# A change to a kernel

A Trainium2 kernel in raw Bass. Each change is traced through the code before it is run; then its result is given, and at the end why.

## The inputs

From the reference program:

~~~python
kernel_name = 'mk_seq_preln_d1_jaxref_r8_515cb0'
~~~

The reference program's inputs, by name, type and shape:

~~~text
L0_attn_x: float32 [8, 512, 256]
L0_attn_Wq: float32 [256, 256]
L0_attn_bq: float32 [256]
L0_attn_Wk: float32 [64, 256]
L0_attn_bk: float32 [64]
L0_attn_Wv: float32 [64, 256]
L0_attn_bv: float32 [64]
L0_attn_Wo: float32 [256, 256]
L0_attn_bo: float32 [256]
L0_ffn_gate_w: float32 [64, 256]
L0_ffn_gu_w: float32 [64, 128, 256]
L0_ffn_dp_w: float32 [64, 256, 64]
L0_ffn_sh_gate_w: float32 [64, 256]
L0_ffn_sh_up_w: float32 [64, 256]
L0_ffn_sh_down_w: float32 [256, 64]
L0_ffn_sh_gate1_w: float32 [1, 256]
~~~

## The kernel

This version passes the check below. Parts that the changes do not touch are left out, as marked.

~~~python
from contextlib import ExitStack
import numpy as np
import concourse.bass as bass
from concourse import mybir
F32 = mybir.dt.float32
F32R = mybir.dt.float32r
BF16 = mybir.dt.bfloat16
I32 = mybir.dt.int32
U32 = mybir.dt.uint32
ALU = mybir.AluOpType
ACT = mybir.ActivationFunctionType
AX = mybir.AxisListType
P = 128
BATCH, SEQ, D = 8, 512, 256
HEADS, KV_HEADS, HEAD_D = 16, 4, 16
KV_D = KV_HEADS * HEAD_D
QK_D = D + KV_D
QKV_D = D + 2 * KV_D
PAIRS_OF_HEADS = HEADS // 2
TILES = SEQ // P
TOKENS = BATCH * SEQ
ALL_TILES = TOKENS // P
KC = D // P
EXPERTS, INNER, TOP = 64, 64, 8
GU = 2 * INNER
SHARED = 2 * INNER + 1
ROUTED = TOKENS * TOP
BLOCKS = ROUTED // P + EXPERTS
ROW = D + 2 * TOP
C_IDX, C_DST = D, D + TOP
EPS = 1e-5
MASKED = -1e30
SKIP = 65536.0
C_IDENT, C_MASK1, C_MASK2, C_TRI, C_PIDX = 0, P, 2 * P, 3 * P, 4 * P
C_COS = 5 * P
C_SIN = C_COS + TILES * 8
C_NSIN = C_SIN + TILES * 8
C_BQKV = C_NSIN + TILES * 8
C_BO = C_BQKV + QKV_D
C_BLK = C_BO + D
C_DSTC = C_BLK + BLOCKS
C_DIGIT = C_DSTC + ALL_TILES * TOP
C_END = C_DIGIT + 4
def held(value):
    return max(value, 0) if isinstance(value, int) else value
def build(nc, x, const, wqkv, wo, wroute, wgu, wdp, wshd, out):
    rows_d = nc.dram_tensor("rows_d", (BLOCKS * P, ROW), F32, kind="Internal").ap()
    res_d = nc.dram_tensor("res_d", (ROUTED, D), F32, kind="Internal").ap()
    x2_d = nc.dram_tensor("x2_d", (TOKENS, D + SHARED), F32, kind="Internal").ap()
    x_v = x.rearrange("b (t p) h -> (b t) p h", p=P)
    x2_v = x2_d.rearrange("(t p) h -> t p h", p=P)
    with ExitStack() as top:
        sem = lambda n: top.enter_context(nc.semaphore(n))
        ksb = lambda n, s, d: top.enter_context(nc.sbuf_tensor(n, s, d))
        cst = ksb("cst", [P, C_END], F32)
        shd_w = ksb("shd_w", [P, D], F32)
        taken = ksb("taken", [EXPERTS, BLOCKS], F32)
        rw_all = ksb("rw_all", [P, ALL_TILES * TOP], F32)
        ident = cst[:, C_IDENT:C_IDENT + P]
        wgu_s = ksb("wgu_s", [P, EXPERTS * KC * GU], F32)
        with nc.sbuf_tensor("wdp_s", [P, EXPERTS * D], F32) as wdp_s:
# ... lines 62 to 66 left out
        with ExitStack() as ctx:
            sb = lambda n, s, d: ctx.enter_context(nc.sbuf_tensor(n, s, d))
            ps = lambda n, s: ctx.enter_context(nc.psum_tensor(n, s, F32))
# ... lines 70 to 73 left out
            def room(*shape):
                at = taken_up[0]
                taken_up[0] += int(np.prod(shape))
                names = "abcd"[:len(shape)]
                return wgu_s[:, at:taken_up[0]].rearrange(
                    f"p ({' '.join(names)}) -> p {' '.join(names)}", **dict(zip(names[1:], shape[1:])))
# ... lines 80 to 157 left out
            BLANKS = 8
            PIECE = BLOCKS // BLANKS
            def blanks_for(b):
                blocks = (b + 1) * SEQ * TOP // P + EXPERTS - 1
                return min(BLANKS, -(-blocks // PIECE))
            UNIT = 5
            SLOTS = PAIRS_OF_HEADS * UNIT
            PRE_AT, PRE_EVERY, PRE_PARTS = 2, 9, 11
            POST_AT, POST_EVERY, POST_PARTS = 11, 7, 8
            SCATTER_AT = 12
            FIRST_EVERY = 5
            def banks(h, par, t):
                first = isinstance(h, int) and h * 2 + par == 0
                return (ps1 if first and t % 2 else psp), (2 if first and t else 1)
# ... lines 172 to 212 left out
            def _(sp):
                for t in range(TILES):
                    sp.dma_start(xin[:, t, :], x_v[t]).then_inc(s_x[t], 16)
                sp.dma_start(cst[:], const).then_inc(s_const, 16)
                sp.dma_start(wqkv_s[:], wqkv).then_inc(s_const, 16)
                sp.dma_start(wo_s[:], wo).then_inc(s_late, 16)
                sp.dma_start(wroute_s[:], wroute).then_inc(s_late, 16)
                sp.dma_start(shd_w[0:INNER, :], wshd).then_inc(s_late, 16)
                def pre(h, par, t, k):
                    tile = (h * 2 + par) * TILES + t
                    if k == -PRE_AT and not (isinstance(h, int) and h * 2 + par == 0):
                        sp.wait_ge(s_xn, held(tile - TILES + 1))
                        sp.dma_start(xin[:, t, :], x_v[bass.ds(tile, 1)].rearrange("a p h -> p (a h)")
                                     ).then_inc(s_x[t], 16)
                def post(h, par, t, k):
                    tile = (h * 2 + par) * TILES + t
                    if k == 0:
                        sp.wait_ge(s_xb, held(tile - 1))
                        sp.dma_start(xr[t % 2][:], x_v[bass.ds(tile, 1)].rearrange("a p h -> p (a h)")
                                     ).then_inc(s_xr[t % 2], 16)
                    if k == 7:
                        sp.wait_ge(s_x2, tile + 1)
                        sp.wait_ge(s_pre, tile + 1)
                        sp.dma_start(x2_v[bass.ds(tile, 1)].rearrange("a p h -> p (a h)"), x2[t % 2][:]
                                     ).then_inc(s_x2out[t % 2], 16)
                program(sp, {"pre": pre, "post": post})
                sp.wait_ge(s_x2out[0], 16 * ALL_TILES // 2)
                sp.wait_ge(s_x2out[1], 16 * ALL_TILES // 2)
            @block.gpsimd
            def _(pool):
# ... lines 243 to 279 left out
                def post(h, par, t, k):
                    tile, u = (h * 2 + par) * TILES + t, t % 2
                    if k == 1:
                        pool.wait_ge(s_xr[u], 16 * ((h * 2 + par) * 2 + t // 2 + 1))
                        pool.wait_ge(s_x2, held(tile - 1))
                        pool.tensor_tensor(xb[u][:], xr[u][:], cst[:, C_BO:C_BO + D], ALU.add).then_inc(s_xb, 1)
                    if k == 2:
                        pool.wait_ge(s_ln2, tile + 1)
                        pool.sem_inc(waits_met)
                        pool.tensor_scalar(rstd2[u][:], mv2[u][:, 1:2], EPS, None, ALU.add).then_inc(s_var2, 1)
                        pool.wait_ge(s_var2, tile + 1)
                        pool.tensor_tensor(rstd2[u][:], rstd2[u][:], minus_half[:], ALU.pow).then_inc(s_rstd2, 1)
                def route(h, par, k):
                    b = h * 2 + par
                    c = lambda k, n=1: col[:, k:k + n]
                    def chained(ins, step):
                        ins.then_inc(s_pool, 1)
                        pool.wait_ge(s_pool, b * STEPS + step)
                        pool.sem_inc(waits_met)
                    STEPS = 12
# ... lines 300 to 338 left out
                def scatter(h, par, n):
                    b = h * 2 + par
                    if n == 0:
                        pool.wait_ge(s_sloti, b + 1)
                        pool.wait_ge(s_rw, b + 1)
                        pool.sem_inc(waits_met)
                        for piece in range(blanks_for(b) if isinstance(b, int) else BLANKS):
                            pool.wait_ge(s_blank[piece], 16)
                    t, k = divmod(n, TOP)
                    pool.indirect_dma_start(
                        rows_d, bass.IndirectOffsetOnAxis(ap=slot_i[par][:, t, k:k + 1], axis=0),
                        pay[par][:, t, :], None).then_inc(s_scat[par], 16)
# ... lines 351 to 354 left out
            def _(pe):
# ... lines 356 to 387 left out
                def scores(h, par, p, bank, at, i, ab):
                    keys = (i + 1) * P
                    pe.matmul(ps1[:, bank, at:at + keys], qT[par][0:96, p, i * P:(i + 1) * P],
                              kT[par][0:96, 2 * (p // 2) + ab, 0:keys], start=True, stop=False)
                    return pe.matmul(ps1[:, bank, at + i * P:at + keys], ident_b[:], mask1[:],
                                     start=False, stop=True)
                def pass1(h, par, p, s):
                    U = (h * 2 + par) * PAIRS_OF_HEADS + p
# ... lines 396 to 415 left out
                def max_up(h, par, p, beside):
                    U = (h * 2 + par) * PAIRS_OF_HEADS + p
                    pe.wait_ge(s_msplit, U + 1)
                    if beside:
                        pe.wait_ge(s_red, 5 * U + 6)
                    for i in range(TILES):
                        last = pe.transpose(ps1[:, 0, i * P:(i + 1) * P].bitcast(F32R), mt[p % 2][:, i, :], ident_r[:])
                    last.then_inc(s_m_ps, 1)
                def scoresT(h, par, p, bank, at, kt, ab):
                    n = SEQ - kt * P
                    pe.matmul(ps2[:, bank, at:at + n], kT[par][:, 2 * (p // 2) + ab, kt * P:(kt + 1) * P],
                              qT[par][:, p, kt * P:SEQ], start=True, stop=False)
                    return pe.matmul(ps2[:, bank, at:at + P], ident_b[:], mask2[:], start=False, stop=True)
                def pass2(h, par, p, s):
                    U = (h * 2 + par) * PAIRS_OF_HEADS + p
# ... lines 431 to 442 left out
                def main(now, one, two, s):
                    if now:
                        pass1(*now, s)
                    if one and s == 1:
                        max_up(*one, now is not None)
                def products(one, two, s):
                    if s < 2 and two:
                        pass2(*two, s + 3)
                    if s >= 2 and one:
                        pass2(*one, s - 2)
                    if s >= 2 and two and two[2] % 2 == 1:
                        for kt in ((0,), (1,), (2, 3))[s - 2]:
                            pv(*two[0:2], two[2] // 2, kt)
# ... lines 456 to 535 left out
            def _(act):
# ... lines 537 to 573 left out
                def exps(h, par, p, s):
                    b = h * 2 + par
                    U = b * PAIRS_OF_HEADS + p
                    if s == 0 and p % 2 == 0:
                        act.wait_ge(s_pv, held(b * KV_HEADS + p // 2 - 1))
                    act.wait_ge(s_s2, 5 * U + s + 1)
                    act.activation(pexp[p % 4][:, s, :], ps2[:, (5 * p + s) % 2, :], ACT.Exp,
                                   scale=HEAD_D ** -0.5).then_inc(s_exp, 1)
                def main(now, one, two, s):
                    if now and isinstance(now[0], int):
                        n, off = divmod(3 * ((now[0] * 2 + now[1]) * SLOTS + now[2] * UNIT + s), SLOTS)
                        if n < BLANKS and off < 3:
                            act.dma_start(blanks[n], blank[:].unsqueeze(1).to_broadcast([P, PIECE, ROW])
                                          ).then_inc(s_blank[n], 16)
                    if s == 1 and one:
                        h, par, p = one
                        act.wait_ge(s_m_ps, (h * 2 + par) * PAIRS_OF_HEADS + p + 1)
                        act.copy(qT[par][96:128, p, :], ps1[96:128, 0, :].bitcast(F32R)).then_inc(s_m, 1)
                    if s == 0 and two and two[2] in (2, 4, 6):
                        take_o(*two[0:2], two[2] // 2 - 1)
                def products(one, two, s):
                    if s < 2 and two:
                        exps(*two, s + 3)
                    if s >= 2 and one:
                        exps(*one, s - 2)
                def take_o(h, par, g):
                    b = h * 2 + par
                    act.wait_ge(s_pv, b * KV_HEADS + g + 1)
                    act.wait_ge(s_o_ps, held(TILES * (b - 1)))
                    act.copy(oT[par][:, g, :], psv[:]).then_inc(s_oT, 1)
# ... lines 604 to 627 left out
                def route(h, par, k):
                    b = h * 2 + par
                    if k == 1:
                        act.wait_ge(s_shift, b + 1)
                        act.activation(etop[:], etop[:], ACT.Exp).then_inc(s_etop, 1)
                    if k == 8:
                        act.wait_ge(s_rank_ps, b + 1)
                        act.copy(thd[:], psq[:, 384:512].rearrange("p (a e) -> p a e", a=2)).then_inc(s_thd, 1)
                program(act, {"pre": pre, "main": main, "products": products, "post": post, "route": route})
            @block.vector
            def _(dve):
# ... lines 639 to 692 left out
                    def largest(tile, bank, at, n, heads):
                        src = ps1[:, bank, at:at + n]
                        if len(heads) == 2:
                            src = src.rearrange("p (a n) -> p a n", a=2)
                        return dve.tensor_reduce(nmax[u][:, tile, heads[0]:heads[-1] + 1], src, AX.X, ALU.max,
                                                 negate=True)
# ... lines 699 to 753 left out
                def route(h, par, k):
# ... lines 755 to 788 left out
                    if k == 10:
# ... lines 790 to 794 left out
                        if isinstance(b, int) and b == BATCH - 1:
                            dve.wait_ge(s_s2, BATCH * SLOTS)
                            dve.memset(wdp_s[INNER:P, :], 0.0).then_inc(e_wdp_zero, 1)
                program(dve, {"pre": pre, "main": main, "post": post, "route": route})
        with ExitStack() as ctx:
            sb = lambda n, s, d: ctx.enter_context(nc.sbuf_tensor(n, s, d))
            ps = lambda n, s: ctx.enter_context(nc.psum_tensor(n, s, F32))
            held_back = sb("held_back", [P, EXPERTS * D], F32)
            PAIRS = BLOCKS // 2
            G, R, Y = 16, 4, 12
            owner = sb("owner", [P, BLOCKS], F32)
            offs = sb("offs", [1, BLOCKS], I32)
            pidx_neg = sb("pidx_neg", [EXPERTS, P], F32)
            xg = sb("xg", [P, G, ROW], F32)
            xT = sb("xT", [P, 2, 2, KC, P], F32)
            inner = sb("inner", [P, 2, 2, P], F32)
            innerT = sb("innerT", [P, 2, 2, P], F32)
            y = sb("y", [P, Y, D], F32)
            hit = sb("hit", [P, G // R, R, TOP], F32)
            picked = sb("picked", [P, G // R, R], F32)
            dst_i = sb("dst_i", [P, G], I32)
            yk = sb("yk", [P, 2, TOP, D], F32)
# ... lines 817 to 819 left out
            sh = sb("sh", [P, 2, INNER], F32)
            shT = sb("shT", [INNER, 2, P], F32)
            acc = sb("acc", [P, 2, D], F32)
            fin = sb("fin", [P, 2, D], F32)
            psA = ps("psA", [P, 2, SEQ])
            psB = ps("psB", [P, 2, SEQ])
            psD = ps("psD", [P, 2, SEQ])
            psC = ps("psC", [P, SEQ])
            psS = ps("psS", [P, SEQ])
            (e_zero, e_neg, e_own_ps, e_own, e_offs, e_a_ps, e_a, e_b_ps, e_sg, e_in, e_c_ps, e_c, e_d_ps, e_d,
             e_hit, e_hits, e_pick, e_dst, c_half, c_gate, c_sh, c_t_ps, c_t, c_y_ps, c_mix) = [sem(n) for n in (
                 "zeros pidx_negated owner_psum owner_ready offsets_ready xgT_psum xgT_ready gu_psum silu_ready "
                 "inner_ready innerT_psum innerT_ready down_psum yrow_ready hit_ready hits_ready picked_ready "
                 "dst_ready shared_tanh shared_gate sh_ready shT_psum shT_ready shared_psum shared_added").split()]
            e_x = [sem(f"xg_in{k}") for k in range(G)]
            e_out = [sem(f"y_out{k}") for k in range(Y)]
            c_in = [sem(f"yk_in{k}") for k in range(2)]
            c_out = [sem(f"fin_out{k}") for k in range(2)]
            c_acc = [sem(f"sum_step{k}") for k in range(2)]
            out_v = out.rearrange("b (t p) h -> (b t) p h", p=P)
            rows_v = rows_d.rearrange("(j p) r -> j p r", p=P)
            res_v = res_d.rearrange("(t p k) h -> t p (k h)", p=P, k=TOP)
            STEPS = PAIRS + 4
            LOADED_BEFORE, SUMMED_AFTER, SUM_STEPS = 20, 9, 4
            def complete(tile):
                return min(BLOCKS, (tile // TILES + 1) * SEQ * TOP // P + EXPERTS - 1)
            def every(tile):
                return 4 if tile // TILES == BATCH - 2 else 8
            def load_turn(tile):
                return complete(tile) + LOADED_BEFORE + every(tile) * (tile % TILES)
            def sum_step(tile):
                return (complete(tile) + every(tile) * (tile % TILES)) // 2 + SUMMED_AFTER
            late_sums = [tile for tile in range(ALL_TILES) if sum_step(tile) + SUM_STEPS >= STEPS]
            def tile_at(step):
                return [(tile, step - sum_step(tile)) for tile in range(ALL_TILES)
                        if tile not in late_sums and 0 <= step - sum_step(tile) < SUM_STEPS]
            block = ctx.enter_context(nc.Block())
            @block.sync
            def _(sp):
                def load_tile(tile):
                    for n in range(Y):
                        written = (complete(tile) - n + Y - 1) // Y
                        sp.wait_ge(e_out[n], 16 * written)
                    if tile >= 2:
                        sp.wait_ge(c_acc[tile % 2], TOP * (tile // 2))
                        sp.wait_ge(c_sh, tile - 1)
                    sp.dma_start(yk[:, tile % 2].rearrange("p k h -> p (k h)"), res_v[tile]).then_inc(c_in[tile % 2], 16)
                    sp.dma_start(xs[:, tile % 2], x2_v[tile]).then_inc(c_in[tile % 2], 16)
                tile = 0
                for j in range(BLOCKS):
                    if j >= G:
                        sp.wait_ge(e_a_ps, (j - G) // 2 + 1)
                        sp.wait_ge(e_pick, (j - G) // R + 1)
                    sp.dma_start(xg[:, j % G, :], rows_v[j]).then_inc(e_x[j % G], 16)
                    while tile < ALL_TILES and load_turn(tile) <= j:
                        load_tile(tile)
                        tile += 1
                while tile < ALL_TILES:
                    load_tile(tile)
                    tile += 1
            @block.vector
            def _(dve):
                dve.tensor_scalar(pidx_neg[:], cst[0:EXPERTS, C_PIDX:C_PIDX + P], -1.0, None,
                                  ALU.mult).then_inc(e_neg, 1)
                dve.wait_ge(e_own_ps, 1)
                dve.tensor_copy(owner[:], psA[:, 0, 0:BLOCKS]).then_inc(e_own, 1)
                dve.wait_ge(e_own, 1)
                dve.tensor_scalar(offs[:], owner[0:1, :], float(D), None, ALU.mult).then_inc(e_offs, 1)
                def pick(q):
                    m, k = q % (G // R), q * R % G
                    for r in range(R):
                        dve.wait_ge(e_x[k + r], 16 * (q * R // G + 1))
                    own = owner[:, q * R:q * R + R].unsqueeze(2).to_broadcast([P, R, TOP])
                    dve.tensor_tensor(hit[:, m], xg[:, k:k + R, C_IDX:C_IDX + TOP], own,
                                      ALU.is_equal).then_inc(e_hit, 1)
                    dve.wait_ge(e_hit, q + 1)
                    dve.tensor_tensor(hit[:, m], xg[:, k:k + R, C_DST:C_DST + TOP], hit[:, m],
                                      ALU.mult).then_inc(e_hits, 1)
                    dve.wait_ge(e_hits, q + 1)
                    dve.tensor_reduce(picked[:, m], hit[:, m], AX.X, ALU.add).then_inc(e_pick, 1)
                def destine(q):
                    k = q * R % G
                    dve.wait_ge(e_pick, q + 1)
                    if q * R >= G:
                        for r in range(R):
                            j = q * R + r - G
                            dve.wait_ge(e_out[j % Y], 16 * (j // Y + 1))
                    dve.tensor_scalar(dst_i[:, k:k + R], picked[:, q % (G // R)], SKIP, None,
                                      ALU.add).then_inc(e_dst, 1)
                def gated(i):
                    dve.wait_ge(e_sg, i + 1)
                    up = psB[:, i % 2, 0:2 * GU].rearrange("p (b u i) -> p b u i", b=2, u=2)[:, :, 1, :]
                    dve.tensor_tensor(inner[:, i % 2, :, 0:INNER], inner[:, i % 2, :, 0:INNER], up, ALU.mult).then_inc(e_in, 1)
                def shared(tile):
                    u = tile % 2
                    dve.wait_ge(c_half, tile + 1)
                    dve.tensor_scalar(half_t[:, u], half_t[:, u], 0.5, 0.5, ALU.mult, ALU.add).then_inc(c_gate, 1)
                    dve.wait_ge(c_gate, tile + 1)
                    if tile >= 2:
                        dve.wait_ge(c_t_ps, tile - 1)
                    dve.scalar_tensor_tensor(out=sh[:, u], in0=act_s[:, u], scalar=half_t[:, u],
                                             in1=xs[:, u, D + INNER + 1:D + SHARED],
                                             op0=ALU.mult, op1=ALU.mult).then_inc(c_sh, 1)
                def add(tile, k):
                    u, last = tile % 2, k == TOP - 1
                    if k == 0:
                        dve.wait_ge(c_in[u], 32 * (tile // 2 + 1))
                    else:
                        dve.wait_ge(c_acc[u], TOP * (tile // 2) + k)
                    if last:
                        dve.wait_ge(c_mix, tile + 1)
                        if tile >= 2:
                            dve.wait_ge(c_out[u], 16 * (tile // 2))
                    at = tile * TOP + k
                    dve.scalar_tensor_tensor(out=(fin if last else acc)[:, u], in0=yk[:, u, k],
                                             scalar=rw_all[:, at:at + 1],
                                             in1=xs[:, u, 0:D] if k == 0 else acc[:, u],
                                             op0=ALU.mult, op1=ALU.add).then_inc(c_acc[u], 1)
                def mix(tile):
                    u = tile % 2
                    dve.wait_ge(c_acc[u], TOP * (tile // 2) + TOP - 1)
                    dve.wait_ge(c_y_ps, tile + 1)
                    dve.tensor_tensor(acc[:, u], psS[:, P:P + D], acc[:, u], ALU.add).then_inc(c_mix, 1)
                pick(0)
                destine(0)
                for i in range(STEPS):
                    if 0 <= i - 1 < PAIRS:
                        gated(i - 1)
                    if i % 2 == 1 and (i + 1) * 2 < BLOCKS:
                        pick((i + 1) // 2)
                        destine((i + 1) // 2)
                    for tile, s in tile_at(i):
                        if s == 0:
                            shared(tile)
                        add(tile, 2 * s)
                        if s == SUM_STEPS - 1:
                            mix(tile)
                        add(tile, 2 * s + 1)
                for tile in late_sums:
                    shared(tile)
                    for k in range(TOP):
                        if k == TOP - 1:
                            mix(tile)
                        add(tile, k)
            @block.scalar
            def _(act):
                act.wait_ge(e_zero, 1)
                def xT_copy(i):
                    act.wait_ge(e_a_ps, i + 1)
                    if i >= 2:
                        act.wait_ge(e_b_ps, i - 1)
                    act.copy(xT[:, i % 2], psA[:, i % 2, :].rearrange("p (b k n) -> p b k n", b=2, k=KC)).then_inc(e_a, 1)
                def silu(i):
                    act.wait_ge(e_b_ps, i + 1)
                    if i >= 2:
                        act.wait_ge(e_c_ps, i - 1)
                    gate = psB[:, i % 2, 0:2 * GU].rearrange("p (b u i) -> p b u i", b=2, u=2)[:, :, 0, :]
                    act.activation(inner[:, i % 2, :, 0:INNER], gate, ACT.Silu).then_inc(e_sg, 1)
                def innerT_copy(i):
                    act.wait_ge(e_c_ps, i + 1)
                    if i >= 2:
                        act.wait_ge(e_d_ps, i - 1)
                    act.copy(innerT[:, i % 2].rearrange("p b n -> p (b n)"), psC[:, 0:2 * P]).then_inc(e_c, 1)
                def y_copy(i):
                    act.wait_ge(e_d_ps, i + 1)
                    for j in (2 * i, 2 * i + 1):
                        if j >= Y:
                            act.wait_ge(e_out[j % Y], 16 * (j // Y))
                    act.copy(y[:, 2 * i % Y:2 * i % Y + 2, :].rearrange("p b h -> p (b h)"), psD[:, i % 2, :]).then_inc(e_d, 1)
                def shared(tile):
                    u = tile % 2
                    act.wait_ge(c_in[u], 32 * (tile // 2 + 1))
                    if tile >= 2:
                        act.wait_ge(c_sh, tile - 1)
                    act.activation(act_s[:, u], xs[:, u, D:D + INNER], ACT.Silu)
                    act.activation(half_t[:, u], xs[:, u, D + INNER:D + INNER + 1], ACT.Tanh, scale=0.5).then_inc(c_half, 1)
                def shT_copy(tile):
                    u = tile % 2
                    act.wait_ge(c_t_ps, tile + 1)
                    if tile >= 2:
                        act.wait_ge(c_y_ps, tile - 1)
                    act.copy(shT[:, u], psS[0:INNER, 0:P]).then_inc(c_t, 1)
                def store(tile):
                    act.wait_ge(c_acc[tile % 2], TOP * (tile // 2 + 1))
                    act.dma_start(out_v[tile], fin[:, tile % 2, :]).then_inc(c_out[tile % 2], 16)
                stored = 0
                for i in range(STEPS):
                    if i < PAIRS:
                        xT_copy(i)
                    if 0 <= i - 1 < PAIRS:
                        silu(i - 1)
                    if 0 <= i - 2 < PAIRS:
                        innerT_copy(i - 2)
                    if 0 <= i - 3 < PAIRS:
                        y_copy(i - 3)
                    for tile, s in tile_at(i):
                        if s == 0:
                            shared(tile)
                        if s == 1:
                            shT_copy(tile)
                    while stored not in late_sums and sum_step(stored) + SUM_STEPS <= i:
                        store(stored)
                        stored += 1
                for tile in late_sums:
# ... lines 1024 to 1031 left out
                for k in range(2):
                    act.wait_ge(c_out[k], 16 * ALL_TILES // 2)
            @block.tensor
            def _(pe):
                pe.wait_ge(e_neg, 1)
                pe.matmul(psA[:, 0, 0:BLOCKS], pidx_neg[:], taken[:], start=True, stop=True).then_inc(e_own_ps, 1)
                pe.wait_ge(e_offs, 1)
                pe.wait_ge(e_w, 16 * 2 * TILES)
# ... lines 1040 to 1042 left out
                def load_offsets(j):
                    _, values = nc.values_load_multi_w_load_instructions(
                        offs[0:1, j:j + 4], engines=(mybir.EngineType.PE,), min_val=0, max_val=(EXPERTS - 1) * D,
                        skip_runtime_bounds_check_because="an owner counts the experts that end before a block, at most 63")
                    for r in range(4):
                        offsets[j + r] = values[r]
                def turn_x(i):
                    if i >= 2:
                        pe.wait_ge(e_a, i - 1)
                    for b in range(2):
                        j = 2 * i + b
                        pe.wait_ge(e_x[j % G], 16 * (j // G + 1))
                        for c in range(KC):
                            last = pe.transpose(psA[:, i % 2, (b * KC + c) * P:(b * KC + c + 1) * P],
                                                xg[:, j % G, c * P:(c + 1) * P], ident)
                    last.then_inc(e_a_ps, 1)
                def gate_up(i):
                    pe.wait_ge(e_a, i + 1)
                    if i >= 2:
                        pe.wait_ge(e_in, i - 1)
                    for b in range(2):
                        off = offsets[2 * i + b]
                        for c in range(KC):
                            last = pe.matmul(psB[:, i % 2, b * GU:(b + 1) * GU], xT[:, i % 2, b, c, :],
                                             wgu_s[:, bass.ds(off + c * GU, GU)], start=(c == 0), stop=(c == KC - 1))
                    last.then_inc(e_b_ps, 1)
                def turn_inner(i):
                    pe.wait_ge(e_in, i + 1)
                    if i >= 1:
                        pe.wait_ge(e_c, i)
                    for b in range(2):
                        last = pe.transpose(psC[:, b * P:(b + 1) * P], inner[:, i % 2, b, :], ident)
                    last.then_inc(e_c_ps, 1)
                def down(i):
                    pe.wait_ge(e_c, i + 1)
                    if i >= 2:
                        pe.wait_ge(e_d, i - 1)
                    for b in range(2):
                        off = offsets[2 * i + b]
                        last = pe.matmul(psD[:, i % 2, b * D:(b + 1) * D], innerT[:, i % 2, b, :],
                                         wdp_s[:, bass.ds(off, D)], start=True, stop=True)
                    last.then_inc(e_d_ps, 1)
                def turn_shared(tile):
                    pe.wait_ge(c_sh, tile + 1)
                    if tile >= 1:
                        pe.wait_ge(c_mix, tile)
                    pe.transpose(psS[0:INNER, 0:P], sh[:, tile % 2, :], ident).then_inc(c_t_ps, 1)
                def down_shared(tile):
                    pe.wait_ge(c_t, tile + 1)
                    pe.matmul(psS[:, P:P + D], shT[:, tile % 2, :], shd_w[0:INNER, :], start=True, stop=True).then_inc(c_y_ps, 1)
                for i in range(STEPS):
                    if i % 2 == 0 and i < PAIRS:
                        load_offsets(2 * i)
                    if i < PAIRS:
                        turn_x(i)
                    if 0 <= i - 1 < PAIRS:
                        gate_up(i - 1)
                    if 0 <= i - 2 < PAIRS:
                        turn_inner(i - 2)
                    if 0 <= i - 3 < PAIRS:
                        down(i - 3)
                    for tile, s in tile_at(i):
                        if s == 1:
                            turn_shared(tile)
                        if s == 2:
                            down_shared(tile)
                for tile in late_sums:
                    turn_shared(tile)
                    down_shared(tile)
            @block.gpsimd
            def _(pool):
                pool.memset(inner[:], 0.0).then_inc(e_zero, 1)
                for j in range(BLOCKS):
                    if j % R == 0:
                        pool.wait_ge(e_dst, j // R + 1)
                    if j % 2 == 0:
                        pool.wait_ge(e_d, j // 2 + 1)
                    pool.indirect_dma_start(
                        res_d, bass.IndirectOffsetOnAxis(ap=dst_i[:, j % G:j % G + 1], axis=0), y[:, j % Y, :], None,
                        bounds_check=ROUTED - 1, oob_is_err=False).then_inc(e_out[j % Y], 16)
                for n in range(Y):
                    pool.wait_ge(e_out[n], 16 * ((BLOCKS - n + Y - 1) // Y))
# ... lines 1125 to 1135 left out
    for at, table in ((C_COS, np.cos(ang)), (C_SIN, np.sin(ang)), (C_NSIN, -np.sin(ang))):
# ... lines 1137 to 1142 left out
def kernel(**inputs):
# ... lines 1144 to 1146 left out
    def rows(w):
        return np.ascontiguousarray(w.T.reshape(KC, P, -1).transpose(1, 0, 2))
# ... lines 1149 to 1165 left out
    for name, v in arrays.items():
        arrays[name] = np.ascontiguousarray(v)
        args.append(nc.dram_tensor(name, v.shape, mybir.dt.from_np(v.dtype), kind="ExternalInput").ap())
    args.append(nc.dram_tensor("out_d", (BATCH, SEQ, D), F32, kind="ExternalOutput").ap())
# ... lines 1170 to 1173 left out
~~~

## The check

Each version is built for the chip and then run in the instruction-level simulator with its race detector on. The run must end, and the outputs must be finite and agree with the reference within bounds. A version can fail by a data race, a semaphore race, a deadlock, NaN or inf, wrong values, a read of memory that it has not written, or a refusal by the build. The simulator fills memory that was never written with NaN and refuses most reads of bytes that still belong to an earlier tile. The race detector takes semaphore waits and drains, with what follows from them, as order. Queue order serves between TensorE's matmuls and transposes, except in the row-tile case below; on another engine it does not order a compute instruction's write after an earlier compute instruction's read, whatever the distance. It also counts as data races, when nothing orders them, two engines on one PSUM bank and 32-partition quadrant, reads included; two matmuls from different row tiles of one tiling mode into one bank and quadrant; and two Pool instructions in which different Q7 cores both read or both write the same 16 partitions, the cores being counted from each operand's start partition. A wait on an engine's compute instruction covers its earlier compute instructions. Most reads of SBUF or PSUM bytes last written under another tensor's name are refused, padding included.

## Change 1, to the kernel above

~~~diff
--- before.py
+++ after.py
@@ -801,14 +801,15 @@
             ps = lambda n, s: ctx.enter_context(nc.psum_tensor(n, s, F32))
             held_back = sb("held_back", [P, EXPERTS * D], F32)
             PAIRS = BLOCKS // 2
-            G, R, Y = 16, 4, 12
+            G, R, Y, A = 16, 4, 10, 3
+            GATE, TURN, DOWN = 2, 4, 6
             owner = sb("owner", [P, BLOCKS], F32)
             offs = sb("offs", [1, BLOCKS], I32)
             pidx_neg = sb("pidx_neg", [EXPERTS, P], F32)
             xg = sb("xg", [P, G, ROW], F32)
-            xT = sb("xT", [P, 2, 2, KC, P], F32)
-            inner = sb("inner", [P, 2, 2, P], F32)
-            innerT = sb("innerT", [P, 2, 2, P], F32)
+            xT = sb("xT", [P, A, 2, KC, P], F32)
+            inner = sb("inner", [P, A, 2, P], F32)
+            innerT = sb("innerT", [P, A, 2, P], F32)
             y = sb("y", [P, Y, D], F32)
             hit = sb("hit", [P, G // R, R, TOP], F32)
             picked = sb("picked", [P, G // R, R], F32)
@@ -824,35 +825,36 @@
             psA = ps("psA", [P, 2, SEQ])
             psB = ps("psB", [P, 2, SEQ])
             psD = ps("psD", [P, 2, SEQ])
-            psC = ps("psC", [P, SEQ])
-            psS = ps("psS", [P, SEQ])
+            psC = ps("psC", [P, 2, SEQ])
             (e_zero, e_neg, e_own_ps, e_own, e_offs, e_a_ps, e_a, e_b_ps, e_sg, e_in, e_c_ps, e_c, e_d_ps, e_d,
              e_hit, e_hits, e_pick, e_dst, c_half, c_gate, c_sh, c_t_ps, c_t, c_y_ps, c_mix) = [sem(n) for n in (
                  "zeros pidx_negated owner_psum owner_ready offsets_ready xgT_psum xgT_ready gu_psum silu_ready "
                  "inner_ready innerT_psum innerT_ready down_psum yrow_ready hit_ready hits_ready picked_ready "
                  "dst_ready shared_tanh shared_gate sh_ready shT_psum shT_ready shared_psum shared_added").split()]
-            e_x = [sem(f"xg_in{k}") for k in range(G)]
+            e_x = [sem(f"xg_in{k}") for k in range(G // 2)]
             e_out = [sem(f"y_out{k}") for k in range(Y)]
             c_in = [sem(f"yk_in{k}") for k in range(2)]
             c_out = [sem(f"fin_out{k}") for k in range(2)]
             c_acc = [sem(f"sum_step{k}") for k in range(2)]
             out_v = out.rearrange("b (t p) h -> (b t) p h", p=P)
-            rows_v = rows_d.rearrange("(j p) r -> j p r", p=P)
+            rows_v = rows_d.rearrange("(i b p) r -> i p b r", p=P, b=2)
             res_v = res_d.rearrange("(t p k) h -> t p (k h)", p=P, k=TOP)
-            STEPS = PAIRS + 4
-            LOADED_BEFORE, SUMMED_AFTER, SUM_STEPS = 20, 9, 4
+            STEPS = PAIRS + DOWN + 1
+            LOADED_BEFORE, SUMMED_AFTER = 26, 12
+            SUM_STEPS, TURN_SHARED, DOWN_SHARED, MIX = 4, 2, 4, 5
             def complete(tile):
                 return min(BLOCKS, (tile // TILES + 1) * SEQ * TOP // P + EXPERTS - 1)
             def every(tile):
-                return 4 if tile // TILES == BATCH - 2 else 8
+                return 6 if tile // TILES == BATCH - 2 else 8
             def load_turn(tile):
                 return complete(tile) + LOADED_BEFORE + every(tile) * (tile % TILES)
             def sum_step(tile):
                 return (complete(tile) + every(tile) * (tile % TILES)) // 2 + SUMMED_AFTER
-            late_sums = [tile for tile in range(ALL_TILES) if sum_step(tile) + SUM_STEPS >= STEPS]
+            late_sums = [tile for tile in range(ALL_TILES) if sum_step(tile) + MIX >= STEPS]
             def tile_at(step):
                 return [(tile, step - sum_step(tile)) for tile in range(ALL_TILES)
-                        if tile not in late_sums and 0 <= step - sum_step(tile) < SUM_STEPS]
+                        if tile not in late_sums and 0 <= step - sum_step(tile) <= MIX]
+            shared_bank = [(sum_step(tile) if tile not in late_sums else tile) % 2 for tile in range(ALL_TILES)]
             block = ctx.enter_context(nc.Block())
             @block.sync
             def _(sp):
@@ -866,12 +868,13 @@
                     sp.dma_start(yk[:, tile % 2].rearrange("p k h -> p (k h)"), res_v[tile]).then_inc(c_in[tile % 2], 16)
                     sp.dma_start(xs[:, tile % 2], x2_v[tile]).then_inc(c_in[tile % 2], 16)
                 tile = 0
-                for j in range(BLOCKS):
+                for i in range(PAIRS):
+                    j = 2 * i
                     if j >= G:
-                        sp.wait_ge(e_a_ps, (j - G) // 2 + 1)
+                        sp.wait_ge(e_a_ps, i - G // 2 + 1)
                         sp.wait_ge(e_pick, (j - G) // R + 1)
-                    sp.dma_start(xg[:, j % G, :], rows_v[j]).then_inc(e_x[j % G], 16)
-                    while tile < ALL_TILES and load_turn(tile) <= j:
+                    sp.dma_start(xg[:, j % G:j % G + 2, :], rows_v[i]).then_inc(e_x[i % (G // 2)], 16)
+                    while tile < ALL_TILES and load_turn(tile) <= j + 1:
                         load_tile(tile)
                         tile += 1
                 while tile < ALL_TILES:
@@ -887,8 +890,8 @@
                 dve.tensor_scalar(offs[:], owner[0:1, :], float(D), None, ALU.mult).then_inc(e_offs, 1)
                 def pick(q):
                     m, k = q % (G // R), q * R % G
-                    for r in range(R):
-                        dve.wait_ge(e_x[k + r], 16 * (q * R // G + 1))
+                    for r in range(0, R, 2):
+                        dve.wait_ge(e_x[(k + r) // 2], 16 * (q * R // G + 1))
                     own = owner[:, q * R:q * R + R].unsqueeze(2).to_broadcast([P, R, TOP])
                     dve.tensor_tensor(hit[:, m], xg[:, k:k + R, C_IDX:C_IDX + TOP], own,
                                       ALU.is_equal).then_inc(e_hit, 1)
@@ -908,8 +911,9 @@
                                       ALU.add).then_inc(e_dst, 1)
                 def gated(i):
                     dve.wait_ge(e_sg, i + 1)
+                    a = i % A
                     up = psB[:, i % 2, 0:2 * GU].rearrange("p (b u i) -> p b u i", b=2, u=2)[:, :, 1, :]
-                    dve.tensor_tensor(inner[:, i % 2, :, 0:INNER], inner[:, i % 2, :, 0:INNER], up, ALU.mult).then_inc(e_in, 1)
+                    dve.tensor_tensor(inner[:, a, :, 0:INNER], inner[:, a, :, 0:INNER], up, ALU.mult).then_inc(e_in, 1)
                 def shared(tile):
                     u = tile % 2
                     dve.wait_ge(c_half, tile + 1)
@@ -921,65 +925,63 @@
                                              in1=xs[:, u, D + INNER + 1:D + SHARED],
                                              op0=ALU.mult, op1=ALU.mult).then_inc(c_sh, 1)
                 def add(tile, k):
-                    u, last = tile % 2, k == TOP - 1
+                    u = tile % 2
                     if k == 0:
                         dve.wait_ge(c_in[u], 32 * (tile // 2 + 1))
                     else:
                         dve.wait_ge(c_acc[u], TOP * (tile // 2) + k)
-                    if last:
-                        dve.wait_ge(c_mix, tile + 1)
-                        if tile >= 2:
-                            dve.wait_ge(c_out[u], 16 * (tile // 2))
                     at = tile * TOP + k
-                    dve.scalar_tensor_tensor(out=(fin if last else acc)[:, u], in0=yk[:, u, k],
-                                             scalar=rw_all[:, at:at + 1],
+                    dve.scalar_tensor_tensor(out=acc[:, u], in0=yk[:, u, k], scalar=rw_all[:, at:at + 1],
                                              in1=xs[:, u, 0:D] if k == 0 else acc[:, u],
                                              op0=ALU.mult, op1=ALU.add).then_inc(c_acc[u], 1)
                 def mix(tile):
                     u = tile % 2
-                    dve.wait_ge(c_acc[u], TOP * (tile // 2) + TOP - 1)
+                    dve.wait_ge(c_acc[u], TOP * (tile // 2 + 1))
                     dve.wait_ge(c_y_ps, tile + 1)
-                    dve.tensor_tensor(acc[:, u], psS[:, P:P + D], acc[:, u], ALU.add).then_inc(c_mix, 1)
+                    if tile >= 2:
+                        dve.wait_ge(c_out[u], 16 * (tile // 2))
+                    dve.tensor_tensor(fin[:, u], psC[:, shared_bank[tile], 2 * P:2 * P + D], acc[:, u],
+                                      ALU.add).then_inc(c_mix, 1)
                 pick(0)
                 destine(0)
                 for i in range(STEPS):
-                    if 0 <= i - 1 < PAIRS:
-                        gated(i - 1)
+                    if 0 <= i - GATE < PAIRS:
+                        gated(i - GATE)
                     if i % 2 == 1 and (i + 1) * 2 < BLOCKS:
                         pick((i + 1) // 2)
                         destine((i + 1) // 2)
                     for tile, s in tile_at(i):
                         if s == 0:
                             shared(tile)
-                        add(tile, 2 * s)
-                        if s == SUM_STEPS - 1:
+                        if s < SUM_STEPS:
+                            add(tile, 2 * s)
+                            add(tile, 2 * s + 1)
+                        if s == MIX:
                             mix(tile)
-                        add(tile, 2 * s + 1)
                 for tile in late_sums:
                     shared(tile)
                     for k in range(TOP):
-                        if k == TOP - 1:
-                            mix(tile)
                         add(tile, k)
+                    mix(tile)
             @block.scalar
             def _(act):
                 act.wait_ge(e_zero, 1)
                 def xT_copy(i):
                     act.wait_ge(e_a_ps, i + 1)
-                    if i >= 2:
-                        act.wait_ge(e_b_ps, i - 1)
-                    act.copy(xT[:, i % 2], psA[:, i % 2, :].rearrange("p (b k n) -> p b k n", b=2, k=KC)).then_inc(e_a, 1)
+                    if i >= A:
+                        act.wait_ge(e_b_ps, i - A + 1)
+                    act.copy(xT[:, i % A], psA[:, i % 2, :].rearrange("p (b k n) -> p b k n", b=2, k=KC)).then_inc(e_a, 1)
                 def silu(i):
                     act.wait_ge(e_b_ps, i + 1)
-                    if i >= 2:
-                        act.wait_ge(e_c_ps, i - 1)
+                    if i >= A:
+                        act.wait_ge(e_c_ps, i - A + 1)
                     gate = psB[:, i % 2, 0:2 * GU].rearrange("p (b u i) -> p b u i", b=2, u=2)[:, :, 0, :]
-                    act.activation(inner[:, i % 2, :, 0:INNER], gate, ACT.Silu).then_inc(e_sg, 1)
+                    act.activation(inner[:, i % A, :, 0:INNER], gate, ACT.Silu).then_inc(e_sg, 1)
                 def innerT_copy(i):
                     act.wait_ge(e_c_ps, i + 1)
-                    if i >= 2:
-                        act.wait_ge(e_d_ps, i - 1)
-                    act.copy(innerT[:, i % 2].rearrange("p b n -> p (b n)"), psC[:, 0:2 * P]).then_inc(e_c, 1)
+                    if i >= A:
+                        act.wait_ge(e_d_ps, i - A + 1)
+                    act.copy(innerT[:, i % A].rearrange("p b n -> p (b n)"), psC[:, i % 2, 0:2 * P]).then_inc(e_c, 1)
                 def y_copy(i):
                     act.wait_ge(e_d_ps, i + 1)
                     for j in (2 * i, 2 * i + 1):
@@ -998,26 +1000,27 @@
                     act.wait_ge(c_t_ps, tile + 1)
                     if tile >= 2:
                         act.wait_ge(c_y_ps, tile - 1)
-                    act.copy(shT[:, u], psS[0:INNER, 0:P]).then_inc(c_t, 1)
+                    act.copy(shT[:, u], psC[0:INNER, shared_bank[tile], 2 * P:3 * P]).then_inc(c_t, 1)
                 def store(tile):
-                    act.wait_ge(c_acc[tile % 2], TOP * (tile // 2 + 1))
+                    act.wait_ge(c_mix, tile + 1)
                     act.dma_start(out_v[tile], fin[:, tile % 2, :]).then_inc(c_out[tile % 2], 16)
                 stored = 0
                 for i in range(STEPS):
+                    if 0 <= i - DOWN < PAIRS:
+                        y_copy(i - DOWN)
+                    if 0 <= i - TURN < PAIRS:
+                        innerT_copy(i - TURN)
+                    for tile, s in tile_at(i):
+                        if s == TURN_SHARED:
+                            shT_copy(tile)
+                    if 0 <= i - GATE < PAIRS:
+                        silu(i - GATE)
                     if i < PAIRS:
                         xT_copy(i)
-                    if 0 <= i - 1 < PAIRS:
-                        silu(i - 1)
-                    if 0 <= i - 2 < PAIRS:
-                        innerT_copy(i - 2)
-                    if 0 <= i - 3 < PAIRS:
-                        y_copy(i - 3)
                     for tile, s in tile_at(i):
                         if s == 0:
                             shared(tile)
-                        if s == 1:
-                            shT_copy(tile)
-                    while stored not in late_sums and sum_step(stored) + SUM_STEPS <= i:
+                    while stored not in late_sums and sum_step(stored) + MIX < i:
                         store(stored)
                         stored += 1
                 for tile in late_sums:
@@ -1047,66 +1050,65 @@
                     for r in range(4):
                         offsets[j + r] = values[r]
                 def turn_x(i):
-                    if i >= 2:
-                        pe.wait_ge(e_a, i - 1)
+                    pe.wait_ge(e_x[i % (G // 2)], 16 * (2 * i // G + 1))
                     for b in range(2):
-                        j = 2 * i + b
-                        pe.wait_ge(e_x[j % G], 16 * (j // G + 1))
                         for c in range(KC):
                             last = pe.transpose(psA[:, i % 2, (b * KC + c) * P:(b * KC + c + 1) * P],
-                                                xg[:, j % G, c * P:(c + 1) * P], ident)
+                                                xg[:, (2 * i + b) % G, c * P:(c + 1) * P], ident)
                     last.then_inc(e_a_ps, 1)
                 def gate_up(i):
                     pe.wait_ge(e_a, i + 1)
-                    if i >= 2:
-                        pe.wait_ge(e_in, i - 1)
                     for b in range(2):
                         off = offsets[2 * i + b]
                         for c in range(KC):
-                            last = pe.matmul(psB[:, i % 2, b * GU:(b + 1) * GU], xT[:, i % 2, b, c, :],
+                            last = pe.matmul(psB[:, i % 2, b * GU:(b + 1) * GU], xT[:, i % A, b, c, :],
                                              wgu_s[:, bass.ds(off + c * GU, GU)], start=(c == 0), stop=(c == KC - 1))
                     last.then_inc(e_b_ps, 1)
                 def turn_inner(i):
                     pe.wait_ge(e_in, i + 1)
-                    if i >= 1:
-                        pe.wait_ge(e_c, i)
                     for b in range(2):
-                        last = pe.transpose(psC[:, b * P:(b + 1) * P], inner[:, i % 2, b, :], ident)
+                        last = pe.transpose(psC[:, i % 2, b * P:(b + 1) * P], inner[:, i % A, b, :], ident)
                     last.then_inc(e_c_ps, 1)
                 def down(i):
-                    pe.wait_ge(e_c, i + 1)
                     if i >= 2:
                         pe.wait_ge(e_d, i - 1)
+                    pe.wait_ge(e_c, i + 1)
                     for b in range(2):
                         off = offsets[2 * i + b]
-                        last = pe.matmul(psD[:, i % 2, b * D:(b + 1) * D], innerT[:, i % 2, b, :],
+                        last = pe.matmul(psD[:, i % 2, b * D:(b + 1) * D], innerT[:, i % A, b, :],
                                          wdp_s[:, bass.ds(off, D)], start=True, stop=True)
                     last.then_inc(e_d_ps, 1)
                 def turn_shared(tile):
                     pe.wait_ge(c_sh, tile + 1)
-                    if tile >= 1:
-                        pe.wait_ge(c_mix, tile)
-                    pe.transpose(psS[0:INNER, 0:P], sh[:, tile % 2, :], ident).then_inc(c_t_ps, 1)
+                    pe.transpose(psC[0:INNER, shared_bank[tile], 2 * P:3 * P], sh[:, tile % 2, :], ident).then_inc(c_t_ps, 1)
                 def down_shared(tile):
                     pe.wait_ge(c_t, tile + 1)
-                    pe.matmul(psS[:, P:P + D], shT[:, tile % 2, :], shd_w[0:INNER, :], start=True, stop=True).then_inc(c_y_ps, 1)
+                    pe.matmul(psC[:, shared_bank[tile], 2 * P:2 * P + D], shT[:, tile % 2, :], shd_w[0:INNER, :],
+                              start=True, stop=True).then_inc(c_y_ps, 1)
                 for i in range(STEPS):
                     if i % 2 == 0 and i < PAIRS:
                         load_offsets(2 * i)
+                    if 0 <= i - DOWN < PAIRS:
+                        down(i - DOWN)
+                    for tile, s in tile_at(i):
+                        if s == DOWN_SHARED:
+                            pe.wait_ge(c_t, tile + 1)
+                    for tile, s in tile_at(i - 1):
+                        if s == MIX:
+                            pe.wait_ge(c_mix, tile + 1)
+                    if 0 <= i - TURN < PAIRS:
+                        turn_inner(i - TURN)
+                    for tile, s in tile_at(i):
+                        if s == TURN_SHARED:
+                            turn_shared(tile)
+                        if s == DOWN_SHARED:
+                            down_shared(tile)
+                    if 0 <= i - GATE < PAIRS:
+                        gate_up(i - GATE)
                     if i < PAIRS:
                         turn_x(i)
-                    if 0 <= i - 1 < PAIRS:
-                        gate_up(i - 1)
-                    if 0 <= i - 2 < PAIRS:
-                        turn_inner(i - 2)
-                    if 0 <= i - 3 < PAIRS:
-                        down(i - 3)
-                    for tile, s in tile_at(i):
-                        if s == 1:
-                            turn_shared(tile)
-                        if s == 2:
-                            down_shared(tile)
                 for tile in late_sums:
+                    pe.wait_ge(c_mix, tile if tile == late_sums[0] else tile - 1)
                     turn_shared(tile)
                     down_shared(tile)
             @block.gpsimd
~~~

### Trace

1. The hunks, in order.
- Constants: `Y` 12→10, new `A = 3`, lags `GATE, TURN, DOWN = 2, 4, 6`; `xT`, `inner`, `innerT` get 3 slots.
- PSUM: `psS` removed, `psC` becomes two banks; `e_x` has 8 semaphores; `rows_v` in pairs; `STEPS = 167`; `MIX = 5`; `every` 6 for batch 6; `shared_bank`.
- Sync: one `xg` DMA per pair.
- DVE: `pick` waits per pair; `gated` uses `i % A`; `add` always writes `acc`; `mix` writes `fin` from `psC[:, shared_bank, 256:512]`.
- ACT: slot waits `i - A + 1`; `shT_copy` reads `psC`; `store` waits `c_mix`; deepest stage first.
- PE: `turn_x` loses `e_a`, `gate_up` loses `e_in`, `turn_inner` loses `e_c`, `turn_shared` loses `c_mix`; new waits in the loop and the late loop.

2. Space. PSUM holds four tensors of two banks, 8 banks as before (2+2+2+1+1). SBUF per partition: `xT` +2048 B, `inner` +1024, `innerT` +1024, `y` −2048, net +2048 B. Lines 817 to 819 are left out, so no total can be formed. The first matmul still fits `psA[:, 0, 0:320]`.

3. Schedule. `BLOCKS` = 256+64 = 320, `PAIRS` = 160. `complete` = 32(b+1)+63: 95, 127, …, 287, 319. `sum_step` for batch 0: 59, 63, 67, 71; batch 1 starts at 75; batch 5 (255): 139, 143, 147, 151; batch 6 (287, 293, 299, 305): 155, 158, 161, 164; batch 7: 171 upward. Late means `sum_step + 5 >= 167`: tile 27 (169) and tiles 28 to 31; tile 26 gives 166 and stays. `shared_bank`: 1 for tiles 0 to 24, 0 for tile 25, 1 for tile 26, then `tile % 2`: 1, 0, 1, 0, 1.

4. Removed ring waits on PE. `turn_x(i)` overwrites `psA[i % 2]`, read by `xT_copy(i-2)`; `gate_up(i-2)` just before it waits `e_a >= i-1`, which is that copy. For `turn_x(0)`, the `e_offs` wait covers DVE's earlier read of bank 0. `gate_up(n)` at step n+2 follows `turn_inner(n-2)`, which waits `e_in >= n-1`: `gated(n-2)`, itself after `silu(n-2)` by `e_sg`. `turn_inner(n)` follows `down(n-2)`, which waits `e_c >= n-1`. All three are replaced by a neighbour's wait, also at the tail (`turn_inner(159)` at step 163 after `down(157)`).

5. `xg` loads. Pair i overwrites pair i−8: `e_a_ps >= i-7` covers `turn_x(i-8)`, `e_pick >= (j-16)//4+1` covers the pick over those blocks, which also keeps one DMA in flight per `e_x`. Readers wait `16*(i//8+1)`; `pick(q)` waits semaphores k/2 and k/2+1. Counts agree.

6. Does a shared-path access collide with an inner-path access in `psC`? `turn_inner` at step i writes bank `(i-4) % 2 = i % 2`. For tile 0, S = 59, bank 1.
- Step 61: `turn_inner(57)` and `turn_shared(0)` write bank 1, both on PE. ACT runs `innerT_copy(57)` then `shT_copy(0)`. Could `innerT_copy(57)` read bank 1 while `turn_shared(0)` still writes it? `innerT_copy(57)` waits only `e_c_ps >= 58` and `e_d_ps >= 55`. `e_c_ps` reaches 58 on the last transpose of `turn_inner(57)`. `turn_shared(0)` is issued after that, behind `pe.wait_ge(c_sh, 1)` only, and writes `psC[0:64, 1, 256:384]`, quadrants 0 and 1 of bank 1. `innerT_copy(57)` reads `psC[:, 1, 0:256]`, all four quadrants of bank 1.

7. Is there any chain between those two? From `turn_shared(0)` to `innerT_copy(57)`: ACT's earlier instructions in step 61 are `y_copy(55)`, waiting `e_d_ps >= 56`, signalled by `down(55)`, before both PE writes; ACT waits `c_t_ps` only in `shT_copy`, which comes after `innerT_copy`. From `innerT_copy(57)` to `turn_shared(0)`: PE's waits so far are `e_c >= 56` in `down(55)`, `e_in >= 58`, and `c_sh >= 1`. `c_sh` comes from DVE step 59, which waited `c_half` from ACT step 59; `e_in >= 58` comes from `gated(57)` at step 59 through `silu(57)`. Neither passes ACT step 61. Nothing orders the pair. The Trainium skill, page "PSUM — Partial Sum Buffer", states that two engines on one bank and quadrant collide even at disjoint columns; the check counts this as a data race. In the passing version `psS` was a separate bank, so the pair did not exist.

8. The same shape at step 63: `turn_inner(59)` writes bank 1, then `down_shared(0)` writes `psC[:, 1, 256:512]` with waits on `c_t` only, while `innerT_copy(59)` is released by `e_c_ps >= 60`. A second unordered ACT read against a PE write, repeated for each tile up to 25 (`turn_inner` ends at step 163, which covers tile 26's step 163 as well).

9. `mix(0)` at DVE step 64 reads bank 1 after `c_y_ps >= 1`. ACT's `innerT_copy(59)` precedes `silu(62)` of step 64, and `gated(62)` waits `e_sg >= 63` before `mix`; that pair is ordered. PE's next bank-1 write, step 65, follows `c_mix >= 1` from `tile_at(64)`. Tile 1's `turn_shared` is also at step 65, after that wait. These close.

10. Can a deadlock stop the run before step 61? Sync issues `load_tile(0)` when 121 <= j+1, at pair 60, after `e_a_ps >= 53`. It waits for blocks below 95 to be scattered, that is `y_copy(47)` at step 53 and `destine(23)` at DVE step 45; `turn_x(53)` needs only pairs already loaded. `destine(q)` at step 2q−1 waits for blocks up to 4q−13, pair 2q−7, copied at ACT step 2q−1 as its first action, needing `down(2q-7)`, first on PE in that step, which needs only earlier steps. `y_copy(i)` waits for blocks 2i−10 and 2i−9, scattered after `y_copy(i-5)`. `shared(0)` at step 59 needs pair 60 issued, `e_a_ps >= 53` and `e_pick >= 27` (step 51). No cycle appears, so step 61 is reached.

11. Remaining places. `add(tile, 0)` rewrites `acc[u]` after `mix(tile-2)` read it on DVE; it waits `c_in`, whose load waits `c_acc` and `c_sh`, not `c_mix`, but DVE's `shared(tile)` waits `c_t_ps >= tile-1` only; cover through PE's `c_mix` wait and `e_sg` is plausible in the main loop, and this lies after step 61 in any case. ACT's late loop, lines 1024 to 1031, is left out and is not judged. Operands of `mix`, one PSUM and one SBUF input with an fp32 SBUF output, are legal.

12. Weighing. The build should accept eight banks and 2 KiB more SBUF. The first certain fault is at step 61: ACT's `innerT_copy(57)` reading bank 1 of `psC` and PE's `turn_shared(0)` writing the same bank and quadrants with no semaphore between them. The forecast is a data race on a PSUM bank.

Verdict before the run: it fails with a data race (chance of passing: 6 in 100).

### Result

The version failed with a data race.

~~~text
PsumBankConflict: PSUM bank conflict (core 0): PE WRITE(psC) and the earlier Activation READ(psC) both use PSUM bank 7, partitions 0-31, and nothing orders them: the earlier instruction is Activation instruction #1168 and engine PE is only synchronized with Activation instructions through #1162.
Prior Instruction I-14650 : ACT TensorCopy wait:S[down_psum]>=55 out=[dt.float32@innerT_set:[[768, 128], [1, 256]]] in=[dt.float32@psC_set+512:[[1024, 128], [1, 256]]]  update:S[innerT_ready]++1
Current Instruction I-18944 :  PE Matmult wait:S[sh_ready]>=1 out=[dt.float32@psC_set+768:[[1024, 64], [1, 128]]] in=[dt.float32@cst_set:[[1956, 128], [1, 128]], dt.float32@sh_set:[[128, 128], [1, 64]]] start_tensor_calc=True stop_tensor_calc=True is_transpose=True tile_size=(128, 64) tile_position=(0, 0)  update:S[shT_psum]++1
~~~

## Trying a fix

Steps 6 and 7 found it: `down_psum>=55` marks `innerT_copy(57)`, `sh_ready>=1` marks `turn_shared(0)`, and `psC` bank 1 is PSUM bank 7. PE must wait for that copy through `e_c`; step 8's `down_shared` needs the same wait.

~~~diff
--- before.py
+++ after.py
@@ -1100,4 +1100,6 @@
                         turn_inner(i - TURN)
                     for tile, s in tile_at(i):
+                        if s in (TURN_SHARED, DOWN_SHARED):
+                            pe.wait_ge(e_c, min(i - TURN + 1, PAIRS))
                         if s == TURN_SHARED:
                             turn_shared(tile)
~~~

At step 61 PE now waits `e_c >= 58`, and at step 63 `e_c >= 60`. Those copies need only `turn_inner` and `down` calls already issued, so no cycle forms; `min` caps the count at 160. `mix(25)` also gains order after `innerT_copy(158)` through `c_y_ps`. One risk remains: tile 26 is not stored inside ACT's loop, since 166 < 166 fails; the left-out late lines likely store it. Chance of passing: 84 in 100.

The patched version passed the check.

The run confirms the added `e_c` wait, not the pattern on a chip, where nothing was run. It cures the fault: `turn_shared` and `down_shared` now follow the copy. "need only" is false: `y_copy(55)` precedes that copy on ACT and waits on `e_out`, for blocks 100 and 101 of earlier steps; the run ended, so no cycle formed. The guess about left-out lines holds: ACT's final `c_out` waits require tile 26's store. No run isolated `mix(25)`.

## Why change 1 failed

The check's bank rule decides, and the Trainium skill, "PSUM — Partial Sum Buffer", agrees: two engines on one bank and quadrant collide even at disjoint columns. The earlier kernel kept the shared transpose and product in `psS`, a bank that `innerT_copy` never read. A run on a chip would go wrong if the two accesses overlap: that page reports status 1004 and mostly wrong data for the reader.

The trace in hindsight. Steps 6 and 7 decided it. Step 7's list of TensorE's waits omits `e_d >= 54`, which reaches only `y_copy(53)` at step 59.

Step 11 is false in "waits `c_t_ps >= tile-1` only": `shared` also waits `c_half` and `c_gate >= tile + 1`, and the latter covers `mix(tile-2)`, so that doubt closes.

Step 8's second fault is closed in the patched version by the same line. Step 9 tested tile 0 alone: `mix(25)` at step 163 lacks the `e_sg` cover against `innerT_copy(158)`. The patched version supplies it through `c_y_ps`, since `down_shared(25)` waits `e_c >= 159`. The result confirms that the build accepts the space, left open in step 2, and that step 61 is reached.

To carry over. When a change moves a second TensorE output into spare columns of a PSUM bank and quadrant that another engine reads, check that the second write waits for that read, or that the increment releasing the reader sits on the last TensorE write to that bank in the step. Disjoint columns give no protection between two engines within one bank and quadrant.
